# A change to a kernel

A Trainium2 kernel in raw Bass. Each change is traced through the code before it is run; then its result is given, and at the end why.

## The inputs

The reference program's inputs, by name, type and shape:

~~~text
L0_attn_x: float32 [8, 512, 128]
L0_attn_W_qkv: float32 [3072, 128]
L0_attn_b_qkv: float32 [3072]
L0_attn_W_o: float32 [128, 1024]
L0_attn_b_o: float32 [128]
L0_ffn_gate_w: float32 [8, 128]
L0_ffn_w_up: float32 [8, 256, 128]
L0_ffn_w_down: float32 [8, 128, 256]
L0_ffn_expert_bias: float32 [8]
L1_attn_Wq: float32 [128, 128]
L1_attn_Wk: float32 [128, 128]
L1_attn_Wv: float32 [128, 128]
L1_ffn_w_gate: float32 [352, 128]
L1_ffn_w_up: float32 [352, 128]
L1_ffn_w_down: float32 [128, 352]
~~~

## The kernel

This version passes the check below. Parts that the changes do not touch are left out, as marked.

~~~python
from contextlib import ExitStack
import concourse.bass as bass
from concourse import mybir
ALU = mybir.AluOpType
ACT = mybir.ActivationFunctionType
AX = mybir.AxisListType.X
F32 = mybir.dt.float32
F32R = mybir.dt.float32r
BF16 = mybir.dt.bfloat16
I32 = mybir.dt.int32
P = 128
def macaron_kernel(nc, x_in, W_qkv, b_qkv, W_o, b_o, gate_w, w_up, w_down, expert_bias,
                   Wq, Wk, Wv, f_gate, f_up, f_down, out, stages=("moe0", "attn0", "moe1", "ffn0", "attn1", "ffn1")):
    NB, S, D = x_in.shape
# ... lines 15 to 19 left out
    NPR = b_qkv.shape[0] // 3 // P
    DH = P // 2
# ... lines 22 to 31 left out
    with ctx:
# ... lines 33 to 69 left out
        at = 0
# ... lines 71 to 77 left out
        at = 0
        v = [carve(TPB * HD).rearrange("p (t n) -> p t n", n=HD) for _ in range(2)]
        prob = [carve(2 * ROWS[TPB]).rearrange("p (h n) -> p h n", h=2) for _ in range(2)]
        at = 0
# ... lines 82 to 101 left out
        xscale = sb("xscale", [P, S // BLK])
        xnudged = sb("xnudged", [P, S // BLK])
        xinv = sb("xinv", [P, S // BLK])
        a_max = [sb(f"a_max{i}", [P, 2]) for i in range(2)]
        a_sum = [sb(f"a_sum{i}", [P, 1]) for i in range(2)]
        a_inv = [sb(f"a_inv{i}", [P, 1]) for i in range(4)]
        r_ln = sb("r_ln", [P, TPB])
        q_twice = [sb(f"q_twice{i}", [P, 2, S], F32R) for i in range(2)]
        k_parts = [sb(f"k_parts{i}", [P, 2, S], F32R) for i in range(2)]
        q_lo = [sb(f"q_lo{i}", [P, S], F32R) for i in range(2)]
        nmax = [sb(f"nmax{i}", [P, 2 * TPB]) for i in range(2)]
        sums = [sb(f"sums{i}", [P, 2 * TPB]) for i in range(2)]
        rinv = [sb(f"rinv{i}", [P, 2 * TPB]) for i in range(2)]
        vscaled = [sb(f"vscaled{i}", [P, 2 * TPB, DH]) for i in range(2)]
        zT = [sb(f"zT{i}", [P, S]) for i in range(2)]
        mv = sb("mv", [P, TPB, 2])
        st6 = sb("st6", [P, TPB, 6])
        rstd = sb("rstd", [P, TPB])
        shift = sb("shift", [P, TPB])
        rstd_pow = sb("rstd_pow", [P, TPB])
        yn = sb("yn", [P, TPB, D])
        yT_hi = [sb(f"yT_hi{i}", [P, S], F32R) for i in range(2)]
        yT_lo = [sb(f"yT_lo{i}", [P, S], F32R) for i in range(2)]
        exp_l = sb("exp_l", [P, TPB, NE])
        den = sb("den", [P, TPB, NE])
        score = sb("score", [P, TPB, NE])
        biased = sb("biased", [P, TPB, NE])
        beats = sb("beats", [P, TPB, NE, NE])
        ties = sb("ties", [P, TPB, NE, NE])
        rank = sb("rank", [P, TPB, NE])
        wsel = sb("wsel", [P, TPB, NE])
        wrest = sb("wrest", [P, TPB, NE])
        w3 = sb("w3", [P, TPB, 3, NE], BF16)
        w3T = [sb(f"w3T{i}", [3 * NE, S], BF16) for i in range(2)]
        wb = [sb(f"wb{i}", [P, S]) for i in range(2)]
        tbuf = [sb(f"tbuf{i}", [P, S]) for i in range(3)]
        hbuf = [sb(f"hbuf{i}", [P, S]) for i in range(3)]
        oT = sb("oT", [P, S])
        load = sems("load", "x0 x up down gate bias qkv wo f w1")
        setup = sems("setup", "id_zero id consts tri pick mask tr hi lo pad fq bv bvc")
        done = sems("done", " ".join(stages))
        stored = sem("stored")
# ... lines 144 to 150 stand in the diff
        M = {}
        own = {}
        for name in stages:
            kind = name if name in kinds else name[:-1]
            if kind not in own:
                own[kind] = [sems(kind, kinds[kind]), 0]
            M[name] = own[kind][0] if name in kinds else tuple(own[kind])
            own[kind][1] += NPAIR
        def after(name):
            return done[stages[stages.index(name) - 1]]
        def alone(eng):
            eng.sem_inc(passed, 1)
        def weight_groups():
            flat_hi, flat_lo = (w[:, :, :].rearrange("p c n -> p (c n)") for w in (qkvT_hi, qkvT_lo))
            router = [([stage[0:NE, 2 * CH, :]], gateT_hi[:, :], gateT_lo[:, :], load["gate"], 16)]
            up = [([stage[:, 4 * g + k, :] for k in range(4)], upT_hi[:, 4 * g:4 * g + 4, :], upT_lo[:, 4 * g:4 * g + 4, :],
                   load["up"], 16) for g in range(CH // 4)]
            down = [([stage[:, CH + 4 * g + k, :] for k in range(4)], downT[:, 4 * g:4 * g + 4, :], None, load["down"], 16)
                    for g in range(CH // 4)]
            qkv = [([stage[:, Q0 + 4 * g + k, :] for k in range(4)], flat_hi[:, g * S:(g + 1) * S], flat_lo[:, g * S:(g + 1) * S],
                    load["qkv"], 48) for g in range(3 * NPR // 4)]
            wo = [([stage[:, O0 + 4 * g + k, :] for k in range(4)], woT[:, 4 * g:4 * g + 4, :], None, load["wo"], 16)
                  for g in range(NPR // 4)]
            fp4 = [([fstage[0:min(P, F - t * P), (w * FT + t) * P:(w * FT + t + 1) * P] for t in range(FT)], dst, None,
                    setup["fq"], QSTEPS) for w, dst in enumerate((fgT[:, :], fuT[:, :]))]
            fp4 += [([fstage[:, (2 * FT + t) * P:(2 * FT + t + 1) * P] for t in range(FT)], fdT[:, :, :], None,
                     setup["fq"], QSTEPS)]
            return router + up, down, qkv + wo, fp4
        QSTEPS = 10
        ACT_STEP = 6
        PARTS = [1 + CH // 4, CH // 4, 3 * NPR // 4 + NPR // 4, 3]
        def numbered(part):
            n0 = sum(PARTS[:part])
            return [(n0 + i, bank[7] if part == 3 else bank[(n0 + i) % 4], group)
                    for i, group in enumerate(weight_groups()[part])]
        Q0 = 2 * CH + 1
        O0 = Q0 + 3 * NPR
        MAGIC = 1.5 * 2.0 ** 22
        def quant_steps(vec, pool, y, val, exp, q, mx, sc, nud, inv):
            blocks = y.shape[1] // BLK
            yb, vb, eb, qb = (t.rearrange("p (b k) -> p b k", k=BLK) for t in (y, val, exp, q))
            wide = [P, blocks, BLK]
            over = lambda t: t[:, 0:blocks].rearrange("p (b a) -> p b a", a=1).broadcast_to(wide)
            return [
# ... lines 195 to 197 left out
                lambda: vec.reciprocal(inv[:, 0:blocks], nud[:, 0:blocks]),
                lambda: pool.tensor_tensor(vb, yb, over(inv), ALU.mult),
                lambda: vec.tensor_scalar(exp.bitcast(I32), val.bitcast(I32), 0x40800000, None, ALU.bitwise_and),
                lambda: nc.scalar.activation(exp, exp, ACT.Identity, scale=MAGIC / 2, bias=magic[:, :]),
                lambda: vec.tensor_tensor(val, val, exp, ALU.add),
                lambda: vec.tensor_tensor(val, val, exp, ALU.subtract),
# ... lines 204 to 253 left out
        def weights_tensor(pe, part):
            for n, b, (tiles, hi, lo, ready, count) in numbered(part):
                pe.wait_ge(ready, count)
                back = 1 if part == 3 else 4
                if n >= back:
                    pe.wait_ge(setup["hi"], n - back + 1)
                    if part < 3:
                        pe.wait_ge(setup["lo"], n - back + 1)
# ... lines 262 to 265 left out
        def weights_scalar(act, part):
            for n, b, (tiles, hi, lo, ready, count) in numbered(part):
                act.wait_ge(setup["tr"], n + 1)
                width = sum(t.shape[0] for t in tiles)
                nc.scalar.activation(hi, b[:, 0:width], ACT.Copy).then_inc(setup["hi"], 1)
        def weights_vector(dve, part):
            for n, b, (tiles, hi, lo, ready, count) in numbered(part):
                dve.wait_ge(setup["hi"], n + 1)
                width = sum(t.shape[0] for t in tiles)
                if lo is not None:
                    ins = nc.vector.tensor_tensor(lo, b[:, 0:width], hi.bitcast(F32), ALU.subtract)
                else:
                    ins = nc.vector.engine_nop()
                ins.then_inc(setup["lo"], 1)
# ... lines 280 to 294 left out
        def ln_stats(dve, s, T, n, links):
            for t in range(TPB):
                nc.vector.bn_stats(st6[:, t, :], x[:, T.tile(n, t), :]).then_inc(s["dch"], 1)
            for t in range(TPB):
                dve.wait_ge(s["dch"], T.of(links, n, t + 1))
                if t == 0:
                    dve.wait_ge(s["rstd"], T.of(1, n))
                    dve.wait_ge(s["yn"], T.of(TPB, n))
                alone(dve)
                nc.vector.bn_aggr(mv[:, t, :], st6[:, t, :]).then_inc(s["stat"], 1)
        def ln_norm(dve, s, T, n):
            dve.wait_ge(s["rstd"], T.of(1, n + 1))
            dve.wait_ge(s["yT"], T.of(1, n))
            for t in range(TPB):
                nc.vector.tensor_scalar(yn[:, t, :], x[:, T.tile(n, t), :], mv[:, t, 0:1], rstd[:, t:t + 1],
                                        ALU.subtract, ALU.mult).then_inc(s["yn"], 1)
        def ln_norm_scalar(act, s, T, n):
            act.wait_ge(s["rstd"], T.of(1, n + 1))
            act.wait_ge(s["yT"], T.of(1, n))
            for t in range(TPB):
                nc.scalar.activation(yn[:, t, :], x[:, T.tile(n, t), :], ACT.Identity, scale=rstd[:, t:t + 1],
                                     bias=shift[:, t:t + 1]).then_inc(s["yn"], 1)
        def ln_rstd(pool, s, T, n, rms=False, shifted=False):
            links = 6 if rms else 3 if shifted else 1
            k = 0
            def link(ins):
                nonlocal k
                k += 1
                ins.then_inc(s["pch"], 1)
                pool.wait_ge(s["pch"], T.of(links, n, k))
                alone(pool)
            pool.wait_ge(s["stat"], T.of(TPB, n + 1))
            pool.wait_ge(s["yn"], T.of(TPB, n))
            alone(pool)
            link(nc.gpsimd.tensor_scalar(rstd_pow[:, :], mv[:, :, 1], LN_EPS, None, ALU.add))
            if shifted:
                link(nc.gpsimd.tensor_tensor(rstd[:, :], rstd_pow[:, :], minus_half[:, :], ALU.pow))
                link(nc.gpsimd.tensor_tensor(shift[:, :], mv[:, :, 0], rstd[:, :], ALU.mult))
                nc.gpsimd.tensor_tensor(shift[:, :], shift[:, :], minus_one[:, :], ALU.mult).then_inc(s["rstd"], 1)
                return
            if not rms:
                nc.gpsimd.tensor_tensor(rstd[:, :], rstd_pow[:, :], minus_half[:, :], ALU.pow).then_inc(s["rstd"], 1)
# ... lines 337 to 342 left out
            nc.gpsimd.tensor_tensor(rstd[:, :], rstd_pow[:, :], r_ln[:, :], ALU.mult).then_inc(s["rstd"], 1)
        def following(name):
            i = stages.index(name) + 1
            if i == len(stages):
                return None
            s, base = M[stages[i]] if isinstance(M[stages[i]], tuple) else (M[stages[i]], 0)
            return s, Turn(0, 2, base), stages[i] if stages[i] in kinds else stages[i][:-1]
        def next_stats(dve, name, s, T, updated, count):
            dve.wait_ge(updated, count)
            dve.wait_ge(s["rstd"], T.of(1, 2))
            dve.wait_ge(s["yn"], T.of(TPB, 2))
            if following(name):
                s2, T2, kind = following(name)
                ln_stats(dve, s2, T2, 0, 8 if kind == "moe" else TPB)
        def next_rstd(pool, name, s, T):
            pool.wait_ge(s["yn"], T.of(TPB, 2))
            if following(name):
                s2, T2, kind = following(name)
                ln_rstd(pool, s2, T2, 0, rms=kind == "attn0", shifted=kind == "ffn")
        def next_norm_vector(dve, name, s, T):
            if following(name) and following(name)[2] != "ffn":
                dve.wait_ge(s["yT"], T.of(1, 2))
                ln_norm(dve, *following(name)[0:2], 0)
        def next_norm_scalar(act, name, s, T):
            if following(name) and following(name)[2] == "ffn":
                act.wait_ge(s["yT"], T.of(1, 2))
                ln_norm_scalar(act, *following(name)[0:2], 0)
        def next_quantise(eng, name, ks):
            if following(name) and following(name)[2] == "ffn":
                s2, T2, _ = following(name)
                for k in ks:
                    if k:
                        eng.wait_ge(s2["xq"], T2.of(QSTEPS, 0, k))
                    else:
                        eng.wait_ge(s2["yn"], T2.of(TPB, 1))
                    x_steps()[k]().then_inc(s2["xq"], 1)
        G = 2 * CH
        class Turn:
            def __init__(self, i, batches=2, base=0):
                self.i, self.batches, self.base = i, batches, base
            def at(self, per, k):
                return self.i * per + (self.base * per + k)
            def of(self, per, n, k=0):
                return self.at(per * self.batches, per * n + k)
            def tile(self, n, t=0):
                return self.i * (self.batches * TPB) + (n * TPB + t)
# ... lines 389 to 396 left out
        def before(k, first):
            return max(0, k) if first else k
        def last_use(k, per, first):
            assert per % 3 == 2
            return before(max(k - 2, min(k, 1) - 1), first)
        def moe_vector(dve, name):
            s, base = M[name]
            LINKS = 8
            def prep_lo(T, n):
                dve.wait_ge(s["hi"], T.at(2, n + 1))
                nc.vector.tensor_tensor(yT_lo[n % 2][:, :], bank[7][:, :], yT_hi[n % 2][:, :].bitcast(F32),
                                        ALU.subtract).then_inc(s["lo"], 1)
# ... lines 409 to 412 left out
            def prep_rank(T, n):
# ... lines 414 to 418 left out
                nc.vector.tensor_tensor(ties[:, :, :, :], bi, bj, ALU.is_equal).then_inc(s["dch"], 1)
                nc.vector.tensor_tensor(beats[:, :, :, :], bi, bj, ALU.is_gt).then_inc(s["dch"], 1)
                dve.wait_ge(s["dch"], T.at(2 * LINKS, base + 1))
                nc.vector.tensor_tensor(ties[:, :, :, :], ties[:, :, :, :], tr, ALU.mult).then_inc(s["dch"], 1)
                dve.wait_ge(s["dch"], T.at(2 * LINKS, base + 3))
                nc.vector.tensor_tensor(beats[:, :, :, :], beats[:, :, :, :], ties[:, :, :, :], ALU.add).then_inc(s["dch"], 1)
                dve.wait_ge(s["dch"], T.at(2 * LINKS, base + 4))
# ... lines 426 to 433 left out
            def add_out(T, n):
                dve.wait_ge(s["outT"], T.at(2, n + 1))
# ... lines 436 to 489 left out
        def moe_gpsimd(pool, name):
            s, base = M[name]
            STEPS = 6
            def prep(T, n):
# ... lines 494 to 503 left out
                alone(pool)
# ... lines 505 to 510 left out
                alone(pool)
# ... lines 512 to 514 left out
                alone(pool)
                link(nc.gpsimd.tensor_copy(w3[:, :, 0, :], wsel[:, :, :]))
                link(nc.gpsimd.tensor_tensor(wrest[:, :, :], wsel[:, :, :], w3[:, :, 0, :], ALU.subtract))
                alone(pool)
                link(nc.gpsimd.tensor_copy(w3[:, :, 1, :], wrest[:, :, :]))
                link(nc.gpsimd.tensor_tensor(wsel[:, :, :], wrest[:, :, :], w3[:, :, 1, :], ALU.subtract))
                alone(pool)
# ... lines 522 to 537 left out
        def moe_scalar(act, name):
            s, base = M[name]
            def prep_hi(T, n):
                act.wait_ge(s["yT"], T.at(2, n + 1))
                act.wait_ge(s["u"], T.at(G, max(0, (n - 1) * CH)))
                nc.scalar.activation(yT_hi[n % 2][:, :], bank[7][:, :], ACT.Copy).then_inc(s["hi"], 1)
# ... lines 544 to 547 left out
            def prep_w3T(T, n):
                act.wait_ge(s["w3Tp"], T.at(2, n + 1))
                act.wait_ge(s["bc"], T.at(2 * NE, max(0, (n - 1) * NE)))
                nc.scalar.activation(w3T[n % 2][:, :], bank[7][0:3 * NE, 0:S // 2].bitcast(BF16), ACT.Copy).then_inc(s["w3T"], 1)
            def bcast(T, e):
                act.wait_ge(s["bc"], T.at(2 * NE, e + 1))
                act.wait_ge(s["t"], T.at(G, max(0, CPE * (e - 1))))
                nc.scalar.activation(wb[e % 2][:, :], bank[5][:, :], ACT.Copy).then_inc(s["wb"], 1)
# ... lines 556 to 559 left out
            def evac(T, n):
                act.wait_ge(s["d"], T.at(G, (n + 1) * CH))
                act.wait_ge(s["outT"], T.at(2, n))
                nc.scalar.activation(oT[:, :], bank[3 + n % 2][:, :], ACT.Copy, scale=0.5).then_inc(s["oT"], 1)
# ... lines 564 to 600 left out
        def moe_tensor(pe, name):
            s, base = M[name]
            def prep_transpose(T, n):
                pe.wait_ge(s["yn"], T.at(2 * TPB, (n + 1) * TPB))
                pe.wait_ge(s["w3T"], T.at(2, n))
                for t in range(TPB):
                    last = nc.tensor.transpose(bank[7][:, t * P:(t + 1) * P], yn[:, t, :], ident[:, :])
                last.then_inc(s["yT"], 1)
            def prep_logits(T, n):
                pe.wait_ge(s["lo"], T.at(2, n + 1))
# ... lines 611 to 631 left out
            def up(T, g, first):
                n, c = g // CH, g % CH
                if c == 0:
                    pe.wait_ge(s["lo"], T.at(2, n + 1))
# ... lines 636 to 640 left out
            def down(T, g, first):
                n, c = g // CH, g % CH
                pe.wait_ge(s["h"], T.at(G, g + 1))
                if c == 0:
                    pe.wait_ge(s["oT"], T.at(2, before(n - 1, first)))
                nc.tensor.matmul(bank[3 + n % 2][:, :], downT[:, c, :], hbuf[g % G % 3][:, :], start=c == 0, stop=c == CH - 1)\
                    .then_inc(s["d"], 1)
            def out_transpose(T, n):
                pe.wait_ge(s["oT"], T.at(2, n + 1))
                pe.wait_ge(s["acc"], T.at(2, n))
                for t in range(TPB):
                    last = nc.tensor.transpose(bank[6][:, t * P:(t + 1) * P], oT[:, t * P:(t + 1) * P], ident[:, :])
                last.then_inc(s["outT"], 1)
            def body(T, first, last):
                for g in range(G):
                    for n, o in ((1, 0), (2, CH)):
                        if n == 2 and last:
                            continue
                        if g == o + 4:
                            prep_transpose(T, n)
                        if g == o + 7:
                            prep_logits(T, n)
                        if g == o + 13:
                            prep_w3(T, n)
                    up(T, g, first)
                    if g % CPE == CPE - 1 and (g + 1 < G or not last):
                        bcast(T, (g + 1) // CPE)
                    if g >= 2 or not first:
                        down(T, g - 2, first)
                    if g == 3 and not first:
                        out_transpose(T, -1)
                    if g == CH + 3:
                        out_transpose(T, 0)
                    if name == stages[0] and last and g == G - 4:
                        weights_tensor(pe, 3)
                if last:
                    down(T, G - 2, first)
                    down(T, G - 1, first)
                    out_transpose(T, 1)
            if name == stages[0]:
                pe.wait_ge(setup["id"], 2)
            else:
                pe.wait_ge(after(name), 1)
            for part, step in enumerate((prep_transpose, prep_logits, prep_w3)):
                if name == stages[0]:
                    weights_tensor(pe, part)
                step(Turn(0, 2, base), 0)
            if name == stages[0]:
                pe.wait_ge(setup["lo"], sum(PARTS[:3]))
                pe.wait_ge(setup["pick"], 3)
            bcast(Turn(0, 2, base), 0)
            steps(pe, 2, body, base)
        G0 = 2 * NPR
        T0 = 2 * TPB
        VG = 2 * TPB
# ... lines 696 to 704 stand in the diff
            def transposes(T, n, use):
                pe.wait_ge(s["yn"], T.of(TPB, n + 1))
                pe.wait_ge(s["misc"], use)
                for t in range(TPB):
                    last = nc.tensor.transpose(bank[7][:, t * P:(t + 1) * P], yn[:, t, :], ident[:, :])
                last.then_inc(s["yT"], 1)
            def v_group(T, n, j, use):
                t, half = j % TPB, j // TPB
                if j == 0:
                    pe.wait_ge(s["lo"], T.of(1, n + 1))
                pe.wait_ge(s["misc"], use)
                ts, hs = slice(t * P, (t + 1) * P), slice(half * S, (half + 1) * S)
                yh, yl = yT_hi[n % 2][:, ts], yT_lo[n % 2][:, ts]
                nc.tensor.matmul(bank[7][:, :], yh, qkvT_hi[:, 2, hs], start=True, stop=False)
                nc.tensor.matmul(bank[7][:, :], yh, qkvT_lo[:, 2, hs], start=False, stop=False)
                nc.tensor.matmul(bank[7][:, :], yl, qkvT_hi[:, 2, hs], start=False, stop=True).then_inc(s["vp"], 1)
            def project(T, g, c):
                n, p = g // NPR, g % NPR
# ... lines 723 to 732 stand in the diff
                nc.tensor.matmul(o, qkvT_hi[:, c, ws], yT_lo[n % 2][:, :], start=False, stop=False)
                nc.tensor.matmul(o, qkvT_lo[:, c, ws], yT_hi[n % 2][:, :], start=False, stop=True)\
                    .then_inc(s["pk" if c else "pq"], 1)
# ... lines 736 to 744 stand in the diff
                o = bank[c % 3][:, 0:S - kt * P]
                nc.tensor.matmul(o, k_parts[g % 2][:, h, ks], q_twice[g % 2][:, h, qs], start=True, stop=False)
                nc.tensor.matmul(o, k_parts[g % 2][HALF[h], h, ks], q_lo[g % 2][HALF[h], qs], start=False, stop=False)
                nc.tensor.matmul(o[:, 0:P], ident_bf[:, :], mask_kq[:, :], start=False, stop=True).then_inc(s["s"], 1)
            def attend(T, g, kt):
                pe.wait_ge(s["exp"], T.at(T0 * G0, T0 * g + 2 * kt + 2))
                if kt == 0:
                    pe.wait_ge(s["vs"], T.at(G0, g + 1))
                    pe.wait_ge(s["zc"], T.at(G0, g))
                for h in range(2):
                    last = nc.tensor.matmul(bank[5][h * DH:(h + 1) * DH, kt * P:S], vscaled[g % 2][:, 2 * kt + h, :],
                                            prob[g % 2][:, h, ROWS[kt]:ROWS[kt + 1]], start=kt == 0, stop=kt == TPB - 1)
                if kt == TPB - 1:
                    last.then_inc(s["z"], 1)
            def output(T, g):
                p = g % NPR
                pe.wait_ge(s["zc"], T.at(G0, g + 1))
                if p == 0:
                    pe.wait_ge(s["oT"], T.at(2, g // NPR))
                nc.tensor.matmul(bank[6][:, :], woT[:, p, :], zT[g % 2][:, :], start=p == 0, stop=p == NPR - 1)\
                    .then_inc(s["o"], 1)
            def out_transpose(T, n, use, split):
                pe.wait_ge(s["oT"], T.at(2, n + 1))
                pe.wait_ge(s["misc"], use)
                pe.wait_ge(s["lo"], T.at(2, split))
                for t in range(TPB):
                    last = nc.tensor.transpose(bank[7][:, t * P:(t + 1) * P], oT[:, t * P:(t + 1) * P], ident[:, :])
                last.then_inc(s["outT"], 1)
            def body(T, first, last_turn):
                use = 1 if first else 0
                def misc(k=1):
                    nonlocal use
                    use += k
                    return T.at(MISC, VG - 1 + use - k)
                for g in range(G0):
                    for m in range(T0):
                        scores(T, g, m, first)
                        if g == 0 and first:
                            v_group(T, 0, m, m)
                        if m == 1 and g == 2 and not first:
                            out_transpose(T, -1, misc(), 2)
                        if m == 1 and g == 1:
                            transposes(T, 1, misc(0))
                        if m == 1 and g == NPR + 1 and not last_turn:
                            transposes(T, 2, misc(0))
                        if m == 1 and g == NPR + 2:
                            out_transpose(T, 0, misc(), 2 if last_turn else 3)
                        if m == 0 and (g + 1 < G0 or not last_turn):
                            project(T, g + 1, 0)
                        if m == 2 and (g >= 2 or not first):
                            output(T, g - 2)
                        if m == 3 and (g + 1 < G0 or not last_turn):
                            project(T, g + 1, 1)
                        if m in (3, 6) and 3 <= g < 3 + VG // 2:
                            v_group(T, 1, 2 * (g - 3) + m // 6, misc())
                        if m in (3, 6) and NPR + 3 <= g < NPR + 3 + VG // 2 and not last_turn:
                            v_group(T, 2, 2 * (g - NPR - 3) + m // 6, misc())
                        if m >= T0 - TPB and (g >= 1 or not first):
                            attend(T, g - 1, m - (T0 - TPB))
                if last_turn:
                    output(T, G0 - 2)
                    for kt in range(TPB):
                        attend(T, G0 - 1, kt)
                    output(T, G0 - 1)
                    out_transpose(T, 1, misc(), 2)
                assert use == MISC + 1 - VG if last_turn else use == MISC
            pe.wait_ge(after("attn0"), 1)
            transposes(Turn(0), 0, 0)
            pe.wait_ge(load["w1"], 16 * 5)
            for p in range(NPR):
                last = nc.tensor.matmul(bank[p // 4][:, p % 4 * P:(p % 4 + 1) * P], bqk[:, p, 2:3].broadcast_to([P, P]),
                                        ident[:, :], start=p % 4 == 0, stop=p % 4 == 3, skip_group_check=True)
            last.then_inc(setup["bv"], 1)
            project(Turn(0), 0, 0)
            project(Turn(0), 0, 1)
            pe.wait_ge(setup["mask"], 2)
            pe.wait_ge(setup["bvc"], NPR // 4)
            steps(pe, 2, body)
        def attn0_vector(dve):
            s = M["attn0"]
            def split_y(T, n):
                dve.wait_ge(s["hi"], T.of(1, n + 1))
                nc.vector.tensor_tensor(yT_lo[n % 2][:, :], bank[7][:, :], yT_hi[n % 2][:, :].bitcast(F32), ALU.subtract)\
                    .then_inc(s["lo"], 1)
            def v_bias(T, n, j):
                t, half = j % TPB, j // TPB
                dve.wait_ge(s["vp"], T.of(VG, n, j + 1))
                if j == 0:
                    dve.wait_ge(s["vs"], T.at(G0, max(0, (n - 1) * NPR)))
                nc.vector.tensor_tensor(v[n % 2][:, t, half * S:(half + 1) * S], bank[7][:, :],
# ... lines 835 to 850 stand in the diff
            def tile_max(T, g, m):
                c = T0 * g + m
                dve.wait_ge(s["s"], T.at(T0 * G0, c + 1))
                nc.vector.tensor_reduce(nmax[g % 2][:, m:m + 1], bank[c % 3][:, 0:S - m // 2 * P], AX, ALU.max, negate=True)\
                    .then_inc(s["max"], 1)
            def inverse(T, g):
                dve.wait_ge(s["exp"], T.at(T0 * G0, T0 * (g + 1)))
                nc.vector.reciprocal(rinv[g % 2][:, :], sums[g % 2][:, :]).then_inc(s["inv"], 1)
            def add_out(T, n):
                dve.wait_ge(s["outT"], T.at(2, n + 1))
                xs = x[:, bass.ds(T.tile(n), TPB), :]
                nc.vector.tensor_tensor(xs, xs, bank[7][:, :].rearrange("p (t d) -> p t d", d=D), ALU.add)\
                    .then_inc(s["misc"], 1)
            def body(T, first, last_turn):
                for g in range(G0):
                    for m in range(T0):
                        tile_max(T, g, m)
                        if g == 0 and first:
                            v_bias(T, 0, m)
                        if m == 1:
                            if g >= 1 or not first:
                                inverse(T, g - 1)
                            if g == 0:
                                ln_stats(dve, s, T, 1, A_LINKS)
                            if g == NPR and not last_turn:
                                ln_stats(dve, s, T, 2, A_LINKS)
                            if g == NPR and last_turn:
                                next_stats(dve, "attn0", s, T, s["misc"], 1 + 2 * VG)
                        if m == 5 and g == 0:
                            ln_norm(dve, s, T, 1)
                        if m == 5 and g == NPR and not last_turn:
                            ln_norm(dve, s, T, 2)
                        if m == 5 and g == NPR and last_turn:
                            next_norm_vector(dve, "attn0", s, T)
                        if m == 3 and g == 1:
                            split_y(T, 1)
                        if m == 3 and g == NPR + 1 and not last_turn:
                            split_y(T, 2)
                        if m == 3 and g == NPR + 2:
                            add_out(T, 0)
                        if m == 3 and g == 2 and not first:
                            add_out(T, -1)
                        if g + 1 < G0 or not last_turn:
# ... lines 894 to 901 stand in the diff
                        if m in (4, 7) and 3 <= g < 3 + VG // 2:
                            v_bias(T, 1, 2 * (g - 3) + m // 7)
                        if m in (4, 7) and NPR + 3 <= g < NPR + 3 + VG // 2 and not last_turn:
                            v_bias(T, 2, 2 * (g - NPR - 3) + m // 7)
                if last_turn:
                    inverse(T, G0 - 1)
                    add_out(T, 1)
            dve.wait_ge(after("attn0"), 1)
            split_y(Turn(0), 0)
            dve.wait_ge(setup["bv"], 1)
            for h in range(NPR // 4):
                nc.vector.tensor_copy(bv[:, h * S:(h + 1) * S], bank[h][:, :]).then_inc(setup["bvc"], 1)
# ... lines 914 to 920 stand in the diff
            dve.wait_ge(s["misc"], NB * (1 + VG))
            nc.vector.engine_nop().then_inc(done["attn0"], 1)
        def attn0_scalar(act):
            s = M["attn0"]
            def round_y(T, n):
                act.wait_ge(s["yT"], T.of(1, n + 1))
                act.wait_ge(s["pk"], T.at(G0, max(0, (n - 1) * NPR)))
                nc.scalar.activation(yT_hi[n % 2][:, :], bank[7][:, :], ACT.Copy).then_inc(s["hi"], 1)
            def round_q(T, g, h):
# ... lines 930 to 939 stand in the diff
                                     bias=bqk[HALF[h], g % NPR, 1:2]).then_inc(s["hik"], 1)
            def exponent(T, g, m, first):
                c, kt, h = T0 * g + m, m // 2, m % 2
                act.wait_ge(s["max"], T.at(T0 * G0, c + 1))
                if m == 0:
                    act.wait_ge(s["z"], T.at(G0, before(g - 1, first)))
                nc.scalar.activation(prob[g % 2][:, h, ROWS[kt]:ROWS[kt + 1]], bank[c % 3][:, 0:S - kt * P], ACT.Exp,
                                     bias=nmax[g % 2][:, m:m + 1], accum_out=sums[g % 2][:, m:m + 1]).then_inc(s["exp"], 1)
            def copy_z(T, g, first):
                act.wait_ge(s["z"], T.at(G0, g + 1))
                act.wait_ge(s["o"], T.at(G0, before(g - 1, first)))
                nc.scalar.activation(zT[g % 2][:, :], bank[5][:, :], ACT.Copy).then_inc(s["zc"], 1)
            def evac(T, n):
                act.wait_ge(s["o"], T.at(G0, (n + 1) * NPR))
                act.wait_ge(s["outT"], T.at(2, n))
                nc.scalar.activation(oT[:, :], bank[6][:, :], ACT.Identity, bias=bo[:, :]).then_inc(s["oT"], 1)
            def body(T, first, last_turn):
                for g in range(G0):
                    for m in range(T0):
                        if m == 0 and (g >= 2 or not first):
                            copy_z(T, g - 2, first)
                        exponent(T, g, m, first)
                        if m == 6 and g == NPR and last_turn:
                            next_norm_scalar(act, "attn0", s, T)
                        if m == 2 and g == 1:
                            round_y(T, 1)
                        if m == 2 and g == NPR + 1 and not last_turn:
                            round_y(T, 2)
                        if g + 1 < G0 or not last_turn:
# ... lines 969 to 976 stand in the diff
                        if m == 5 and g == NPR + 1:
                            evac(T, 0)
                        if m == 5 and g == 1 and not first:
                            evac(T, -1)
                if last_turn:
                    copy_z(T, G0 - 2, first)
                    copy_z(T, G0 - 1, first)
                    evac(T, 1)
            act.wait_ge(after("attn0"), 1)
# ... lines 986 to 997 stand in the diff
                    pool.wait_ge(s["misc"], T.at(MISC, 2 * VG if g else VG if first else VG - 1))
                vp = v[g // NPR][:, :, g % NPR * P:(g % NPR + 1) * P].rearrange("p t (h d) -> p t h d", d=DH)
                ri = rinv[g % 2][:, :].rearrange("p (t h a) -> p t h a", h=2, a=1).broadcast_to([P, TPB, 2, DH])
                nc.gpsimd.tensor_tensor(vscaled[g % 2][:, :, :].rearrange("p (t h) d -> p t h d", h=2), vp, ri, ALU.mult)\
                    .then_inc(s["vs"], 1)
            def body(T, first, last_turn):
# ... lines 1004 to 1015 stand in the diff
        LAG = 3
        CHAIN = QSTEPS
        POOL_STEPS = (5, 10)
        def chain_at(T, j, k):
            return T.at(CHAIN * JF // 2, j // 2 * CHAIN + k)
        def h_steps(j):
            b = j % 2
            product = lambda: nc.vector.tensor_tensor(f_h[b], bank[2 + b][:, 0:F], f_sg[b], ALU.mult)
            return [product] + quant_steps(nc.vector, nc.gpsimd, f_h[b], f_v[b], f_e[b], f_q[b][:, 0:F],
                                           bmax[b], bscale[b], bnudged[b], binv[b])
        def x_steps():
            y = yn[:, :, :].rearrange("p t d -> p (t d)")
            return quant_steps(nc.vector, nc.gpsimd, y, f_xv, f_xe, f_x, xmax, xscale, xnudged, xinv)
        def ffn_vector(dve, name):
            s, base = M[name]
            def x_step(T, n, k):
                if k:
                    dve.wait_ge(s["xq"], T.of(QSTEPS, n, k))
                else:
                    dve.wait_ge(s["yn"], T.of(TPB, n + 1))
                x_steps()[k]().then_inc(s["xq"], 1)
            def h_step(T, j, k, first):
                if k:
                    dve.wait_ge(s[f"hc{j % 2}"], chain_at(T, j, k))
                if k == 2 and (j >= 2 or not first):
                    dve.wait_ge(s["hq"], T.at(JF, j - 1))
                h_steps(j)[k]().then_inc(s[f"hc{j % 2}"], 1)
            def add_out(T, j):
                dve.wait_ge(s["o"], T.at(JF, j + 1))
                xs = x[:, T.tile(0, j), :]
                nc.vector.scalar_tensor_tensor(xs, bank[5 + j % 2][:, 0:D], 0.5, xs, ALU.mult, ALU.add).then_inc(s["acc"], 1)
            def body(T, first, last):
                for j in range(JF + LAG + 1 if last else JF):
                    n, t = j // TPB + 1, j % TPB
                    follows = j < JF and not (last and n == 2)
                    if not last and t == TPB - 2:
                        ln_stats(dve, s, T, n + 1, F_LINKS)
                    if last and j == TPB + 1:
                        next_stats(dve, name, s, T, s["acc"], Turn(0, 2, base).of(TPB, 1))
                    if last and j == TPB + 3:
                        next_norm_vector(dve, name, s, T)
# ... lines 1057 to 1124 left out
        def ffn_scalar(act, name):
            s, base = M[name]
            def copy_x(T, n):
                act.wait_ge(s["yT"], T.of(1, n + 1))
                act.wait_ge(s["u"], T.at(JF, max(0, (n - 1) * TPB)))
                nc.scalar.activation(f_xT[n % 2], bank[7][:, :], ACT.Copy).then_inc(s["xT"], 1)
# ... lines 1131 to 1141 left out
            def copy_h(T, j, first):
# ... lines 1143 to 1145 left out
                nc.scalar.activation(f_qT[j % 2], bank[4][:, 0:FT * P].rearrange("p (c t) -> p c t", c=FT), ACT.Copy)\
# ... lines 1147 to 1169 left out
        def ffn_tensor(pe, name):
            s, base = M[name]
            def transpose_x(T, n):
# ... lines 1173 to 1176 left out
                last.then_inc(s["yT"], 1)
# ... lines 1178 to 1219 left out
        def attn1_tensor(pe):
            s = M["attn1"]
            def transpose_y(T, n):
                pe.wait_ge(s["yn"], T.of(TPB, n + 1))
                pe.wait_ge(s["vc"], T.of(1, n))
                for t in range(TPB):
                    last = nc.tensor.transpose(bank[7][:, t * P:(t + 1) * P], yn[:, t, :], ident[:, :])
                last.then_inc(s["yT"], 1)
            def project(T, n, c):
                pe.wait_ge(s["yc"], T.of(1, n + 1))
                pe.wait_ge(s["kc" if c else "qc"], T.of(1, n))
                nc.tensor.matmul(bank[5 + c][:, :], wqk1[:, c, :], a_y[n % 2], start=True, stop=True)\
                    .then_inc(s["pk" if c else "pq"], 1)
# ... lines 1233 to 1238 left out
            def scores(T, j, first):
# ... lines 1240 to 1243 left out
                if j >= 2 or not first:
                    pe.wait_ge(s["exp"], T.at(J1, j - 1))
# ... lines 1246 to 1250 left out
            def transpose_p(T, j, first):
                pe.wait_ge(s["exp"], T.at(J1, j + 1))
# ... lines 1253 to 1291 left out
        def attn1_vector(dve):
            s = M["attn1"]
            def copy_k(T, n):
                dve.wait_ge(s["pk"], T.of(1, n + 1))
# ... lines 1296 to 1305 left out
            def inverse(T, j):
                dve.wait_ge(s["exp"], T.at(J1, j + 1))
                nc.vector.reciprocal(a_inv[j % 4][:, :], a_sum[j % 2][:, :]).then_inc(s["inv"], 1)
            def add_out(T, j):
                dve.wait_ge(s["inv"], T.at(J1, j + 1))
# ... lines 1311 to 1346 left out
        def attn1_scalar(act):
            s = M["attn1"]
            def copy_y(T, n):
                act.wait_ge(s["yT"], T.of(1, n + 1))
                nc.scalar.activation(a_y[n % 2], bank[7][:, :], ACT.Copy).then_inc(s["yc"], 1)
            def copy_q(T, n):
                act.wait_ge(s["pq"], T.of(1, n + 1))
                nc.scalar.activation(a_q[n % 2], bank[5][:, :], ACT.Copy).then_inc(s["qc"], 1)
            def exponent(T, j, first):
                b = j % 2
                act.wait_ge(s["max"], T.at(J1, j + 1))
                if j >= 2 or not first:
                    act.wait_ge(s["pt"], T.at(J1, j - 1))
                    act.wait_ge(s["inv"], T.at(J1, j - 1))
                w = (j % TPB + 1) * P
                nc.scalar.activation(a_p[b][:, 0:w], bank[b][:, 0:w], ACT.Exp, scale=SCALE, bias=a_max[b][:, 1:2],
                                     accum_out=a_sum[b][:, :]).then_inc(s["exp"], 1)
            def copy_p(T, j, first):
# ... lines 1365 to 1368 left out
                nc.scalar.activation(a_pT[j % 2][:, 0:w, :], bank[2 + j % 2][:, 0:w * P].rearrange("p (t d) -> p t d", d=P),
                                     ACT.Copy).then_inc(s["ptc"], 1)
            def body(T, first, last):
                for j in range(J1 + 2 if last else J1):
                    n, qt = j // TPB + 1, j % TPB
                    if j < J1:
# ... lines 1375 to 1377 left out
                        if not (last and n == 2):
                            if qt == 1:
                                copy_y(T, n)
                            if qt == 2:
                                copy_q(T, n)
# ... lines 1383 to 1388 left out
            copy_q(Turn(0), 0)
# ... lines 1390 to 1411 left out
        def _(pool):
            setup_gpsimd(pool)
            for name in stages:
                if name.startswith("moe"):
                    moe_gpsimd(pool, name)
                if name == "attn0":
# ... lines 1418 to 1423 left out
        def _(act):
            for name in stages:
                if name.startswith("moe"):
                    moe_scalar(act, name)
                if name == "attn0":
# ... lines 1429 to 1434 left out
        def _(dve):
            pad_vector(dve)
            for name in stages:
                if name.startswith("moe"):
                    moe_vector(dve, name)
                if name == "attn0":
# ... lines 1441 to 1446 left out
        def _(pe):
            for name in stages:
                if name.startswith("moe"):
                    moe_tensor(pe, name)
                if name == "attn0":
# ... lines 1452 to 1478 left out
~~~

## The check

Each version is built for the chip and then run in the instruction-level simulator with its race detector on. The run must end, and the outputs must be finite and agree with the reference within bounds. A version can fail by a data race, a semaphore race, a deadlock, NaN or inf, wrong values, a read of memory that it has not written, or a refusal by the build. The simulator fills memory that was never written with NaN and refuses most reads of bytes that still belong to an earlier tile. The race detector takes semaphore waits and drains, with what follows from them, as order. Queue order serves between TensorE's matmuls and transposes, except in the row-tile case below; on another engine it does not order a compute instruction's write after an earlier compute instruction's read, whatever the distance. It also counts as data races, when nothing orders them, two engines on one PSUM bank and 32-partition quadrant, reads included; two matmuls from different row tiles of one tiling mode into one bank and quadrant; and two Pool instructions in which different Q7 cores both read or both write the same 16 partitions, the cores being counted from each operand's start partition. A wait on an engine's compute instruction covers its earlier compute instructions. Most reads of SBUF or PSUM bytes last written under another tensor's name are refused, padding included.

## Change 1, to the kernel above

~~~diff
--- before.py
+++ after.py
@@ -144,7 +144,7 @@
         passed = sem("passed")
         kinds = {
             "moe": "stat dch pch rstd yn yT hi lo logit expl pden srec pool redu rank w3 w3Tp w3T u t h d bc wb acc oT outT",
-            "attn0": "dch stat pch rstd yn yT hi lo vp misc pq pk hiq hik loq lok s max exp inv vs z zc o oT outT",
+            "attn0": "dch stat pch rstd yn yT hi lo vp misc pq pk hiq hik loq lok twice s max exp inv vs z zc o oT outT",
             "ffn": "dch stat pch rstd yn yT xq xT g sg u hc0 hc1 hq hT hTc o acc pad",
             "attn1": "dch stat pch rstd yn yT yc pq qc pk kc pv vc s m max exp inv pt ptc o acc",
         }
@@ -696,9 +696,8 @@
         assert VG == T0
         A_LINKS = TPB
         HALF = [slice(0, DH), slice(DH, P)]
-        QN, KN = 3, 2
-        ACT_Q, ACT_K = (1, 2, 5), (3, 4)
-        DVE_Q, DVE_K = (2, 3, 3), (5, 6)
+        ACT_Q, ACT_K = (1, 2), (3, 4)
+        DVE_Q, DVE_K = (2, 3), (5, 6)
         MISC = 2 * (1 + VG)
         def attn0_tensor(pe):
             s = M["attn0"]
@@ -723,10 +722,9 @@
                 if p == 0 and c == 0:
                     pe.wait_ge(s["lo"], T.of(1, n + 1))
                 if c:
-                    pe.wait_ge(s["lok"], T.at(KN * G0, KN * g))
+                    pe.wait_ge(s["lok"], T.at(2 * G0, 2 * g))
                 else:
-                    pe.wait_ge(s["loq"], T.at(QN * G0, QN * g))
-                    pe.wait_ge(s["hiq"], T.at(QN * G0, QN * g))
+                    pe.wait_ge(s["loq"], T.at(2 * G0, 2 * g))
                 ws = slice(p * P, (p + 1) * P)
                 o = bank[3 + c][:, :]
                 nc.tensor.matmul(o, qkvT_hi[:, c, ws], yT_hi[n % 2][:, :], start=True, stop=False)
@@ -736,9 +734,9 @@
             def scores(T, g, m, first):
                 kt, h = m // 2, m % 2
                 if m == 0:
-                    pe.wait_ge(s["hiq"], T.at(QN * G0, QN * (g + 1)))
-                    pe.wait_ge(s["loq"], T.at(QN * G0, QN * (g + 1)))
-                    pe.wait_ge(s["lok"], T.at(KN * G0, KN * (g + 1)))
+                    pe.wait_ge(s["loq"], T.at(2 * G0, 2 * (g + 1)))
+                    pe.wait_ge(s["twice"], T.at(2 * G0, 2 * (g + 1)))
+                    pe.wait_ge(s["lok"], T.at(2 * G0, 2 * (g + 1)))
                 c = T0 * g + m
                 pe.wait_ge(s["exp"], T.at(T0 * G0, last_use(c, T0 * G0, first)))
                 ks, qs = slice(kt * P, (kt + 1) * P), slice(kt * P, S)
@@ -835,16 +833,13 @@
                                         bv[:, half * S:(half + 1) * S], ALU.add).then_inc(s["misc"], 1)
             def rest_q(T, g, h):
                 hs = HALF[h]
-                dve.wait_ge(s["hiq"], T.at(QN * G0, QN * g + h + 1))
+                dve.wait_ge(s["hiq"], T.at(2 * G0, 2 * g + h + 1))
                 nc.vector.scalar_tensor_tensor(q_lo[g % 2][hs, :], bank[3][hs, :], bqk[hs, g % NPR, 0:1],
                                                q_twice[g % 2][hs, h, :].bitcast(F32), ALU.add, ALU.subtract)\
                     .then_inc(s["loq"], 1)
-            def copy_q(T, g):
-                dve.wait_ge(s["hiq"], T.at(QN * G0, QN * g + 2))
-                nc.vector.tensor_copy(q_twice[g % 2][HALF[0], 1, :], q_twice[g % 2][HALF[1], 1, :]).then_inc(s["loq"], 1)
             def rest_k(T, g, h):
                 hs = HALF[h]
-                dve.wait_ge(s["hik"], T.at(KN * G0, KN * g + h + 1))
+                dve.wait_ge(s["hik"], T.at(2 * G0, 2 * g + h + 1))
                 nc.vector.scalar_tensor_tensor(k_parts[g % 2][HALF[1 - h], h, :], bank[4][hs, :], bqk[hs, g % NPR, 1:2],
                                                k_parts[g % 2][hs, h, :].bitcast(F32), ALU.add, ALU.subtract)\
                     .then_inc(s["lok"], 1)
@@ -894,8 +889,6 @@
                             for h in range(2):
                                 if m == DVE_Q[h]:
                                     rest_q(T, g + 1, h)
-                            if m == DVE_Q[2]:
-                                copy_q(T, g + 1)
                             for h in range(2):
                                 if m == DVE_K[h]:
                                     rest_k(T, g + 1, h)
@@ -914,7 +907,6 @@
             dve.wait_ge(setup["bvc"], NPR // 4)
             rest_q(Turn(0), 0, 0)
             rest_q(Turn(0), 0, 1)
-            copy_q(Turn(0), 0)
             rest_k(Turn(0), 0, 0)
             rest_k(Turn(0), 0, 1)
             steps(dve, 2, body)
@@ -930,10 +922,6 @@
                 act.wait_ge(s["pq"], T.at(G0, g + 1))
                 nc.scalar.activation(q_twice[g % 2][HALF[h], h, :], bank[3][HALF[h], :], ACT.Identity,
                                      bias=bqk[HALF[h], g % NPR, 0:1]).then_inc(s["hiq"], 1)
-            def copy_q(T, g):
-                act.wait_ge(s["hiq"], T.at(QN * G0, QN * g + 1))
-                nc.scalar.activation(q_twice[g % 2][HALF[1], 0, :], q_twice[g % 2][HALF[0], 0, :], ACT.Copy)\
-                    .then_inc(s["hiq"], 1)
             def round_k(T, g, h):
                 act.wait_ge(s["pk"], T.at(G0, g + 1))
                 nc.scalar.activation(k_parts[g % 2][HALF[h], h, :], bank[4][HALF[h], :], ACT.Identity,
@@ -969,8 +957,6 @@
                             for h in range(2):
                                 if m == ACT_Q[h]:
                                     round_q(T, g + 1, h)
-                            if m == ACT_Q[2]:
-                                copy_q(T, g + 1)
                             for h in range(2):
                                 if m == ACT_K[h]:
                                     round_k(T, g + 1, h)
@@ -986,12 +972,20 @@
             round_y(Turn(0), 0)
             round_q(Turn(0), 0, 0)
             round_q(Turn(0), 0, 1)
-            copy_q(Turn(0), 0)
             round_k(Turn(0), 0, 0)
             round_k(Turn(0), 0, 1)
             steps(act, 2, body)
         def attn0_gpsimd(pool):
             s = M["attn0"]
+            def copy_q(T, g, first, last):
+                if g >= 1 or not first:
+                    pool.wait_ge(s["vs"], T.at(G0, g - 1))
+                pool.wait_ge(s["rstd"], T.of(1, 0, 1 + (g > 0) + (g > NPR and not last)))
+                for h in range(2):
+                    pool.wait_ge(s["hiq"], T.at(2 * G0, 2 * g + h + 1))
+                    alone(pool)
+                    nc.gpsimd.tensor_copy(q_twice[g % 2][HALF[1 - h], h, :], q_twice[g % 2][HALF[h], h, :]).then_inc(s["twice"], 1)
+                    pool.wait_ge(s["twice"], T.at(2 * G0, 2 * g + h + 1))
             def scale_v(T, g, first):
                 pool.wait_ge(s["inv"], T.at(G0, g + 1))
                 if g % NPR == 0:
@@ -1004,12 +998,17 @@
                 for g in range(G0):
                     if g == 0:
                         ln_rstd(pool, s, T, 1, rms=True)
+                    if g + 1 < G0 or not last_turn:
+                        copy_q(T, g + 1, first, last_turn)
                     scale_v(T, g, first)
                     if g == NPR - 1 and not last_turn:
                         ln_rstd(pool, s, T, 2, rms=True)
                     if g == NPR - 1 and last_turn:
                         next_rstd(pool, "attn0", s, T)
+                        if following("attn0"):
+                            pool.wait_ge(following("attn0")[0]["rstd"], following("attn0")[1].of(1, 1))
             pool.wait_ge(after("attn0"), 1)
+            copy_q(Turn(0), 0, True, False)
             steps(pool, 2, body)
         F_LINKS = TPB
         JF = 2 * TPB
~~~

### Trace

**Step 1, the hunks.**
1. `kinds["attn0"]` gains the semaphore `twice`.
2. `QN`, `KN` and the third entries of `ACT_Q` and `DVE_Q` go away. The q and k counts are now 2 per group.
3. `project` (bank 3 or 4) drops its `hiq` wait; `loq` counts by 2.
4. `scores` drops `hiq` and adds `twice`, at `2 * (g + 1)`.
5. `rest_q` and `rest_k` use the constant 2. The DVE `copy_q` is removed with its `hiq` wait, its body call and its prologue call.
6. The ACT `copy_q` is removed likewise.
7. Pool gains `copy_q`, which writes both foreign halves of `q_twice[g % 2]` and waits on `vs`, `rstd`, `hiq` and `twice`.
8. The Pool body calls it before `scale_v`, adds a wait after `next_rstd`, and makes a prologue call for group 0.

**Step 2, counts.** `hiq` now gets two increments per group, from `round_q` h=0 and h=1. `rest_q(T, g, h)` waits for `2*g + h + 1`: group 0 gives 1 and 2, group 5 gives 11 and 12. `loq` gets two from `rest_q`, and `lok` two from `rest_k`, as before with `KN = 2`. `twice` gets two from Pool. The printed calls hold no remaining `QN` or `KN`. Each of these semaphores has a single incrementing engine, so no count can be met by a mixture of engines.

**Step 3, do the bytes match?** Old DVE: `[HALF[0], 1]` from `[HALF[1], 1]`. Old ACT: `[HALF[1], 0]` from `[HALF[0], 0]`. The new `q_twice[g % 2][HALF[1 - h], h, :]` from `[HALF[h], h, :]` gives the second for h=0 and the first for h=1. All 128 partitions of both planes are therefore written before `scores` reads `q_twice[g % 2][:, h, qs]`, given the `twice` wait. Both operands are SBUF, of one dtype and 64 partitions, so the GPSIMD bar on PSUM is not touched.

**Step 4, does dropping `hiq` in `project` expose bank 3?** `project(g, 0)` overwrites bank 3, which ACT `round_q(g-1)` and DVE `rest_q(g-1)` read. It waits for `loq` 2g. The second `rest_q(g-1)` itself waited for `hiq` 2g, so both ACT reads precede it. The chain covers the bank. In `scores`, `loq` at 2(g+1) implies `hiq` 2(g+1) in the same way.

**Step 5, reuse of `q_twice`.** Can Pool `copy_q(g)` overwrite what `scores(g-2)` still reads? It waits for `hiq` 2g+1. That `round_q` waited for `pq` g+1, raised by `project(g, 0)`, which PE issues in group g-1 after `scores(g-1, 0)`, hence after all of `scores(g-2)`. Matmuls complete in program order.

The other direction is ACT `round_q(g)` overwriting what Pool `copy_q(g-2)` reads. `scores(g-2, 0)` waited for `twice` 2(g-1), and `project(g, 0)` comes later on PE. The `pq` wait then carries it to ACT. For group 2: `scores(0,0)` waits for `twice` 2, `project(2)` is issued in group 1, and `round_q(2)` waits for `pq` 3. Both directions are ordered.

**Step 6, the Pool cores.** With cores counted from the operand start, copy h=0 writes partitions 64-127 with cores 0-3, while `scale_v` and `ln_rstd` write them with cores 4-7. The Trainium skill's GPSIMD reference says consecutive Pool instructions are not a barrier between cores, so between a copy and `scale_v` or `ln_rstd` a wait or an explicit drain is needed.
- After each copy, `pool.wait_ge(s["twice"], ... 2 * g + h + 1)` stands before the next instruction.
- Before a copy, in loop g, the last `scale_v` is that of g-1, with `vs` = g. `copy_q(g+1)` waits for exactly g. In loop 0 of a later turn the wait is i*G0 + 0, covering the previous turn's last one.
- `ln_rstd(1)` in loop 0 raises `rstd` to 2i+2. `copy_q(1)` waits for 2i + 1 + 1. This matches.
- `ln_rstd(2)` at the end of loop NPR-1 raises it to 2i+3. The next copy is group NPR+1, where `g > NPR` adds one: 2i+3.
- `copy_q(NPR)` runs before that `ln_rstd(2)` and asks only for 2i+2, so it does not wait on its own future.
- In the last turn the expression stays at 2i+2, and `next_rstd` increments the following stage's semaphore instead. The added wait at `of(1, 1)` is base*2 + 1, the value after that one increment. It covers this case.
- The prologue copy waits for `rstd` 1, raised by the previous stage's `next_rstd`, and for `after("attn0")`. Whether any Pool instruction of moe0 follows `next_rstd` is in left-out lines.

**Step 7, the two copies against each other.** Copy h=0 reads 0-63 and writes 64-127; h=1 reverses this. No 16 partitions are read twice or written twice across them by different cores. The `twice` wait orders them anyway.

**Step 8, can Pool's queue close a cycle?** PE `scores(g+1, 0)` needs `copy_q(g+1)`, which sits behind `scale_v(g-1)` on Pool. That needs `inverse(g-1)`, issued by DVE in group g, m=1, and reached with scores of group g only. `copy_q(g+1)` also needs `round_q(g+1)` at ACT m=1, 2, fed by `project(g+1, 0)` at PE m=0. None of them needs group g+1 scores.

Loop 0: `ln_rstd(1)` waits for stats that DVE makes at g=0, m=1. These need `scores(0, 0..1)`, and `copy_q(0)` was done in the prologue, or as `copy_q(T, G0)` at the end of the previous turn.

Loop NPR-1: `ln_rstd(2)` or `next_rstd` waits for stats that DVE makes at g=NPR, m=1. Those need `scores(NPR, ...)`, hence `copy_q(NPR)`. It is placed before `scale_v` and `ln_rstd` in that same loop, so it has run. DVE `ln_norm(2)` at m=5 then gets `rstd` 3. The added wait on the next stage's `rstd` is met by the instruction just issued. No cycle closes.

**Step 9, ends of the range.** In a turn that is not last, loop G0-1 calls `copy_q(T, G0)`: `hiq` 2*G0 + 1 and + 2 are the next turn's first two. In the last turn the guard `g + 1 < G0 or not last_turn` skips it, matching `round_q`. The first guard avoids a negative `vs` threshold at group 0.

**Step 10, small matters.** One more semaphore among the lists shown stays under the 256 on the core, of which some are reserved. The Pool copy of already rounded F32R data keeps the values. `alone(pool)` precedes each copy, as it does the Pool copies in `prep`. The remaining DVE neighbours `rest_q` and `rest_k` do not depend on the copy that was removed.

**Step 11, forecast.** No fault was found. The riskiest new access is the Pool copy's cross-half write beside `ln_rstd` and `scale_v` on other cores. The lines that close it are the `rstd` and `vs` waits at the head of `copy_q`, the `twice` wait at its tail, and the wait after `next_rstd`. What remains open is the unseen tail of moe0 on Pool and the builder's view of an F32R Pool copy across partitions. The version is expected to pass.

Verdict before the run: it passes the check (chance of passing: 84 in 100).

### Result

The version passed the check.

## Why change 1 passed

A near version deadlocked:

~~~text
DeadlockException: Deadlock detected!
simulate(): machine quiescent with 17 timeline(s) still parked — deadlock:
  core 0 I-1151: parked on SemWait { wait: SyncWait { sync_type: semaphore, id: 161, ant_name: Some("attn0_rstd"), wait_mode: sem_ge_imm, wait_value: Some(9), wait_reg: None }, receive_overhead_ns: 8 }
  core 0 I-16582: parked on SemWait { wait: SyncWait { sync_type: semaphore, id: 174, ant_name: Some("attn0_twice"), wait_mode: sem_ge_imm, wait_value: Some(116), wait_reg: None }, receive_overhead_ns: 12 }
[cut]
~~~

From that version to this one:

~~~diff
--- before.py
+++ after.py
@@ -978,8 +978,8 @@
         def attn0_gpsimd(pool):
             s = M["attn0"]
-            def copy_q(T, g, first):
+            def copy_q(T, g, first, last):
                 if g >= 1 or not first:
                     pool.wait_ge(s["vs"], T.at(G0, g - 1))
-                pool.wait_ge(s["rstd"], T.of(1, 0, before(1 + (g > 0) + (g > NPR), first)))
+                pool.wait_ge(s["rstd"], T.of(1, 0, 1 + (g > 0) + (g > NPR and not last)))
                 for h in range(2):
                     pool.wait_ge(s["hiq"], T.at(2 * G0, 2 * g + h + 1))
@@ -1000,5 +1000,5 @@
                         ln_rstd(pool, s, T, 1, rms=True)
                     if g + 1 < G0 or not last_turn:
-                        copy_q(T, g + 1, first)
+                        copy_q(T, g + 1, first, last_turn)
                     scale_v(T, g, first)
                     if g == NPR - 1 and not last_turn:
@@ -1006,6 +1006,8 @@
                     if g == NPR - 1 and last_turn:
                         next_rstd(pool, "attn0", s, T)
+                        if following("attn0"):
+                            pool.wait_ge(following("attn0")[0]["rstd"], following("attn0")[1].of(1, 1))
             pool.wait_ge(after("attn0"), 1)
-            copy_q(Turn(0), 0, True)
+            copy_q(Turn(0), 0, True, False)
             steps(pool, 2, body)
         F_LINKS = TPB
~~~

Each new Pool copy works across partition halves with cores counted from the operand start, so it must wait for `ln_rstd` and `scale_v`. The GPSIMD page says consecutive Pool instructions are no barrier between cores. The place easiest to break is the `rstd` threshold in the last turn. There `ln_rstd(2)` is replaced by `next_rstd`, which increments the next stage's semaphore.

At its start, turn i has 2i+1. `ln_rstd(1)` makes it 2i+2, and only a turn that is not last reaches 2i+3. The near version asked for 2i+3 whenever `g > NPR`. Its message shows a wait for `attn0_rstd` 9, so i is 3, while increments end at 8. The other parked wait, `attn0_twice` 116, is 3 * 32 + 2 * 10 with G0 = 16 (NPR = 8, a value that fits the message). That is `scores` of group 9, which needs exactly `copy_q(9)`, the first with `g > NPR`. The message names no engines, so that pairing is likely.

`(g > NPR and not last)` keeps the wait at 8. The wait on `following("attn0")[0]["rstd"]` at `of(1, 1)` then orders the Pool work of `next_rstd` before later copies. The counts come from the code. The pass is a simulator result. The chip was not run.

The trace in hindsight. The forecast was right. Step 6 decided it: "In the last turn the expression stays at 2i+2", with the extra wait taking over for `next_rstd`. That is the very count the near version missed, 9 asked against 8 given. Step 8 also holds: `copy_q(T, g + 1, ...)` stands before `scale_v(T, g, first)`, so no cycle closes. Step 6 left the Pool tail of moe0 open because its lines are left out; the pass shows that the checker finds no hazard there. Step 11 left the builder's view of the F32R Pool copy across halves open; the result shows that the build accepts it.

To carry over. When a copy moves to Pool and waits on another chain's semaphore, count that semaphore's increments in the last turn separately, and where the last turn's work signals another semaphore, check that a wait on that one orders it.
